# A change to a kernel

A Trainium2 kernel in raw Bass. Each change is traced through the code before it is run; then its result is given, and at the end why.

## The inputs

From the reference program:

~~~python
kernel_name = 'mk_macaron_d4_jaxref_r8_278f67'
~~~

The reference program's inputs, by name, type and shape:

~~~text
L0_attn_x: float32 [1, 2048, 128]
L0_attn_Wq: float32 [128, 1024]
L0_attn_Wk: float32 [128, 256]
L0_attn_Wv: float32 [128, 256]
L0_attn_Wconv: float32 [1536, 4]
L0_attn_Wa: float32 [128, 16]
L0_attn_Walpha: float32 [128, 16]
L0_attn_Wb: float32 [128, 4]
L0_attn_A_log: float32 [16]
L0_attn_dt_bias: float32 [16]
L0_attn_norm_w: float32 [64]
L0_attn_Wo: float32 [1024, 128]
L0_ffn_router_w: float32 [8, 128]
L0_ffn_router_b: float32 [8]
L0_ffn_expert_w: float32 [8, 128, 128]
L0_ffn_expert_b: float32 [8, 128]
L1_attn_W_in: float32 [128, 384]
L1_attn_b_in: float32 [384]
L1_attn_W_out: float32 [128, 128]
L1_attn_b_out: float32 [128]
L1_ffn_rw1: float32 [128, 128]
L1_ffn_rb1: float32 [128]
L1_ffn_rw2: float32 [128, 8]
L1_ffn_rb2: float32 [8]
L1_ffn_we1: float32 [8, 128, 512]
L1_ffn_be1: float32 [8, 512]
L1_ffn_we2: float32 [8, 512, 128]
L1_ffn_be2: float32 [8, 128]
L2_attn_guidance_trajectories: float32 [64, 128]
L2_ffn_router_gate: float32 [8, 128]
L2_ffn_w_gate: float32 [8, 512, 128]
L2_ffn_router_up: float32 [8, 128]
L2_ffn_w_up: float32 [8, 512, 128]
L2_ffn_router_down: float32 [8, 512]
L2_ffn_w_down: float32 [8, 128, 512]
L3_attn_a: float32 [128]
L3_attn_b: float32 [128]
L3_attn_w_out: float32 [128, 128]
L3_attn_b_out: float32 [128]
L3_ffn_router_w: float32 [128, 16]
L3_ffn_wg_r: float32 [16, 128, 32]
L3_ffn_wu_r: float32 [16, 128, 32]
L3_ffn_wd_r: float32 [16, 32, 128]
L3_ffn_wg_s: float32 [2, 128, 64]
L3_ffn_wu_s: float32 [2, 128, 64]
L3_ffn_wd_s: float32 [2, 64, 128]
~~~

## The kernel

This version passes the check below. Parts that the changes do not touch are left out, as marked.

~~~python
import numpy as np
import concourse.bass as bass
from concourse import mybir
from contextlib import ExitStack
F32 = mybir.dt.float32
BF16 = mybir.dt.bfloat16
ACT = mybir.ActivationFunctionType
ALU = mybir.AluOpType
AX = mybir.AxisListType
P = 128
D = 128
T = 2048
TB = 512
NB = T // TB
TPB = TB // P
# ... lines 16 to 20 left out
        self.sem, self.start = sem, LEAD
    def at(self, n):
        return n + (self.start + 1)
class Later:
    def __init__(self, counter, by):
        self.counter, self.by, self.sem = counter, by, counter.sem
    def at(self, n):
        return self.counter.at(n + self.by)
# ... lines 29 to 34 left out
        self.bank = [psum[:, b * TB:(b + 1) * TB] for b in range(8)]
# ... lines 36 to 60 left out
class Norm:
    def __init__(self, k, st, xn, left=0, apart=False, variance_bank=1, early=False, later=0, centre_bank=0, ln="ln"):
        self.k, self.xn, self.left, self.early = k, xn, left, early
        self.bank0, self.bank1, self.ln = k.bank[centre_bank], k.bank[variance_bank], ln
        self.square, self.sd = st("ln_square", [P, TB]), st("ln_sd", [P, P])
# ... lines 66 to 68 left out
        self.variance = Later(k.counter(ln + "_variance"), later)
        self.deviation = Later(k.counter(ln + "_deviation"), later)
        self.inverted = Later(k.counter(ln + "_inverted"), later)
        self.spread = Later(k.counter(ln + "_spread"), later)
# ... lines 73 to 80 left out
    def pe_centre(self, pe, n):
        if self.early:
            pe.wait_ge(self.copied.sem, self.copied.at(n - 1))
        else:
            pe.wait_ge(self.normed.sem, self.normed.at(n - 1))
        pe.matmul(self.bank0[:, :], self.k.centre[:, :], self.k.x[:, bass.ts(n, TB)],
                  start=True, stop=True).then_inc(self.centred.sem, 1)
    def act_square(self, act, n):
        act.wait_ge(self.centred.sem, self.centred.at(n))
        act.activation(self.square[:, :], self.bank0[:, :], ACT.Square).then_inc(self.squared.sem, 1)
        copy = act.activation(self.here(n) if self.apart is None else self.apart[:, :], self.bank0[:, :], ACT.Copy)
        if self.early:
            copy.then_inc(self.copied.sem, 1)
    def pe_variance(self, pe, n):
        if self.early:
            pe.wait_ge(self.normed.sem, self.normed.at(n - 1))
        pe.wait_ge(self.squared.sem, self.squared.at(n))
        for j in range(TPB):
            mm = pe.matmul(self.bank1[32 * j:32 * j + 32, 0:P], self.k.mean[:, 0:32], self.square[:, j * P:(j + 1) * P],
                           start=True, stop=True)
        mm.then_inc(self.variance.sem, 1)
    def act_deviation(self, act, n):
        act.wait_ge(self.variance.sem, self.variance.at(n))
        act.activation(self.sd[:, :], self.bank1[:, 0:P], ACT.Sqrt,
                       bias=self.k.ln_eps[:, :]).then_inc(self.deviation.sem, 1)
    def dve_invert(self, dve, n):
        dve.wait_ge(self.deviation.sem, self.deviation.at(n))
        dve.reciprocal(self.sd[:, :], self.sd[:, :]).then_inc(self.inverted.sem, 1)
    def pe_spread(self, pe, n):
        pe.wait_ge(self.inverted.sem, self.inverted.at(n))
        for j in range(TPB):
            mm = pe.matmul(self.bank1[:, j * P:(j + 1) * P], self.k.ident[:, 32 * j:32 * j + 1].to_broadcast([P, P]),
                           self.sd[:, :], start=True, stop=True)
        mm.then_inc(self.spread.sem, 1)
    def dve_norm(self, dve, n, scale=None):
        dve.wait_ge(self.spread.sem, self.spread.at(n))
        here = self.here(n) if self.apart is None else self.xn[:, :]
        centred = here if self.apart is None else self.apart[:, :]
        if scale is None:
            last = dve.tensor_tensor(here, self.bank1[:, :], centred, ALU.mult)
        else:
            last = dve.scalar_tensor_tensor(here, self.bank1[:, :], scale, centred, ALU.mult, ALU.mult)
        last.then_inc(self.normed.sem, 1)
class Route:
    def __init__(self, k, st, name, experts, routers, topk, denominator, rows, bias=None, later=0, bank=1):
        self.k, self.E, self.R, self.topk, self.denominator, self.bias = k, experts, routers, topk, denominator, bias
        self.rows, self.bank1 = rows, k.bank[bank]
        W = self.W = experts * routers
        G = self.G = TPB * routers
# ... lines 130 to 164 left out
    def dve_choose(self, dve, n):
        k, E, G, W, g = self.k, self.E, self.G, self.W, self.by_group
# ... lines 167 to 196 left out
    def dve_weigh(self, dve, n):
        E, G, W, g = self.E, self.G, self.W, self.by_group
# ... lines 199 to 238 left out
class Ahead:
    def __init__(self, k, st, stage, w, loaded, xn=None, banks=(1,), later=NB, scratch=None, norm_later=NB, centre_bank=0, bank=1):
        self.k, self.stage, self.w, self.loaded, self.route = k, stage, w, loaded, None
        self.xn = k.xn if xn is None else xn
        self.norm = Norm(k, st, self.xn, variance_bank=banks[0], later=norm_later, early=(stage == "A1"),
                         centre_bank=centre_bank)
        self.second = Norm(k, st, self.xn, variance_bank=banks[1], later=norm_later, centre_bank=centre_bank) if len(banks) > 1 else None
        self.scale = w["b"] if stage == "A3" else None
# ... lines 247 to 254 left out
    def pe(self, pe, step, n=0):
        if step == "centre":
            self.norm.pe_centre(pe, n)
        elif step == "variance":
            self.norm.pe_variance(pe, n)
        elif step == "spread":
            self.norm.pe_spread(pe, n)
        elif self.route is None:
            return
        elif step == "hidden" and self.stage == "L1":
            pe.wait_ge(self.k.loaded, self.loaded)
            pe.wait_ge(self.norm.normed.sem, self.norm.normed.at(0))
            pe.matmul(self.k.bank[1][:, :], self.w["rw1"], self.xn[:, 0:TB], start=True, stop=True).then_inc(self.r_pre.sem, 1)
        elif step == "logits" and self.stage == "L1":
            pe.wait_ge(self.r_hid.sem, self.r_hid.at(0))
            pe.matmul(self.k.bank[1][0:8, :], self.w["rw2"], self.hidden[:, :], start=True, stop=True).then_inc(self.route.logits.sem, 1)
        elif step == "logits":
            pe.wait_ge(self.k.loaded, self.loaded)
            pe.wait_ge(self.norm.normed.sem, self.norm.normed.at(0))
            pe.matmul(self.route.bank1[0:self.route.W, :], self.w["router_gate_up" if self.stage == "L2" else "router"],
                      self.xn[:, 0:TB], start=True, stop=True).then_inc(self.route.logits.sem, 1)
        elif step == "by_token":
            self.route.pe_by_token(pe, 0)
        elif step == "turn":
            self.route.pe_turn_back(pe, 0)
    def act(self, act, step, n=0):
        if step == "square":
            self.norm.act_square(act, n)
        elif step == "deviation":
            self.norm.act_deviation(act, n)
        elif self.route is None:
            return
        elif step == "hidden" and self.stage == "L1":
            act.wait_ge(self.r_pre.sem, self.r_pre.at(0))
            act.activation(self.hidden[:, :], self.k.bank[1][:, :], ACT.Silu, bias=self.w["rb1"]).then_inc(self.r_hid.sem, 1)
        elif step == "logits":
            self.route.act_logits_out(act, 0)
        elif step == "exp":
            self.route.act_exp(act, 0)
        elif step == "rows":
            self.route.act_rows(act, 0)
    def dve(self, dve, step, n=0):
        if step == "invert":
            self.norm.dve_invert(dve, n)
        elif step == "norm":
            self.norm.dve_norm(dve, n, scale=self.scale)
        elif self.route is None:
            return
        elif step == "choose":
            self.route.dve_choose(dve, 0)
        elif step == "weigh":
            self.route.dve_weigh(dve, 0)
def two_ahead(eng, main, steps, route_step, norm_step, begun=False, norm_after=None, route_after=None):
    if not begun:
        for step in range(steps):
            norm_step(0, step)
        for step in range(steps):
# ... lines 312 to 314 left out
        for step in range(steps):
# ... lines 316 to 337 left out
def top1_ffn(k, w, loads=(), follows=None):
    nc, E = k.nc, 8
    with ExitStack() as s:
        st = lambda name, shape, dt=F32: s.enter_context(nc.sbuf_tensor(k.fresh(name), shape, dt))
        xn = k.xn
        rows = k.rows
        scaled = st("scaled", [P, 2, TB])
        norm = Norm(k, st, xn, variance_bank=5)
        route = Route(k, st, "route", E, 1, 1, "all", rows, bias=w["router_b"])
        spread, scale, used = (k.counter(x) for x in ("spread", "scaled", "expert_used"))
        y_ready, x_done = k.counter("y_ready"), k.counter("x_done")
# ... lines 349 to 351 left out
        ahead = follows(k, st, later=NB, banks=(5,)) if follows else None
        @block.tensor
        def _(pe):
            def logits(n):
# ... lines 356 to 394 left out
            def norm_after(step):
                ahead.pe(pe, {0: 'centre', 2: 'variance', 5: 'spread'}.get(step))
            def route_after(step):
                ahead.pe(pe, {0: 'hidden', 1: 'logits', 2: 'by_token', 7: 'turn'}.get(step))
            two_ahead(pe, expert, E, route_step, norm_step,
                      norm_after=norm_after if ahead else None, route_after=route_after if ahead else None)
        @block.scalar
        def _(act):
# ... lines 403 to 414 left out
            def norm_after(step):
                ahead.act(act, {0: 'square', 2: 'deviation'}.get(step))
            def route_after(step):
                ahead.act(act, {0: 'hidden', 1: 'logits', 4: 'exp', 7: 'rows'}.get(step))
            two_ahead(act, lambda n, e: None, E, route_step, norm_step,
                      norm_after=norm_after if ahead else None, route_after=route_after if ahead else None)
        @block.vector
        def _(dve):
# ... lines 423 to 439 left out
            def add_to_x(n):
                dve.wait_ge(y_ready.sem, y_ready.at(n))
                xb = k.x[:, bass.ts(n, TB)]
                dve.scalar_tensor_tensor(xb, bank_y[:, :], 0.5, xb, ALU.mult, ALU.add).then_inc(x_done.sem, 1)
            def norm_after(step):
                ahead.dve(dve, {4: 'invert', 6: 'norm'}.get(step))
            def route_after(step):
                ahead.dve(dve, {3: 'choose', 5: 'weigh'}.get(step))
            two_ahead(dve, expert, E, route_step, norm_step,
                      norm_after=norm_after if ahead else None, route_after=route_after if ahead else None)
# ... lines 450 to 452 left out
def top2_silu_ffn(k, w, loads=(), begun=False, follows=None):
    nc, E, C = k.nc, 8, 4
    with ExitStack() as s:
        st = lambda name, shape, dt=F32: s.enter_context(nc.sbuf_tensor(k.fresh(name), shape, dt))
        xn = k.xn
        rows = k.rows
# ... lines 459 to 462 left out
        norm = Norm(k, st, xn)
        route = Route(k, st, "route", E, 1, 2, "chosen", rows, bias=w["rb2"])
        spread, spread_out = k.counter("spread"), k.counter("spread_out")
        r_pre, r_hid = k.counter("router_pre"), k.counter("router_hidden")
        pre, act_done = k.counter("hidden_pre"), k.counter("hidden_done")
        y_ready, x_done = k.counter("y_ready"), k.counter("x_done")
        block = s.enter_context(nc.Block())
        load_meanwhile(k, block, loads)
        ahead = follows(k, st, later=NB) if follows else None
# ... lines 472 to 578 left out
        def _(dve):
# ... lines 580 to 587 left out
            def expert(n, e):
                xb = k.x[:, bass.ts(n, TB)]
# ... lines 590 to 597 left out
                dve.scalar_tensor_tensor(xb, weighted[:, :], 0.5, xb, ALU.mult,
                                         ALU.add).then_inc(x_done.sem, 1)
# ... lines 600 to 618 left out
def top2_linear_ffn(k, w, loads=(), begun=False, follows=None):
    nc, E, C = k.nc, 8, 4
    with ExitStack() as s:
        st = lambda name, shape, dt=F32: s.enter_context(nc.sbuf_tensor(k.fresh(name), shape, dt))
        xn = k.xn
        rows = k.rows
# ... lines 625 to 630 left out
        norm = Norm(k, st, xn)
        route = Route(k, st, "route", E, 2, 2, "chosen", rows)
        down_route = Route(k, st, "down_route", E, 1, 2, "chosen", down_rows)
        spread, scale = k.counter("spread"), k.counter("scaled")
# ... lines 635 to 637 left out
        y_ready, x_done = k.counter("y_ready"), k.counter("x_done")
        block = s.enter_context(nc.Block())
        load_meanwhile(k, block, loads)
        ahead = follows(k, st, later=0, banks=(1, 2)) if follows else None
# ... lines 642 to 644 left out
        def _(pe):
            def prepare(n, step):
# ... lines 647 to 655 left out
                elif step == 3:
                    pe.wait_ge(norm.normed.sem, norm.normed.at(n))
                    pe.matmul(k.bank[1][0:2 * E, :], w["router_gate_up"], xn[:, bass.ts(n, TB)],
                              start=True, stop=True).then_inc(route.logits.sem, 1)
# ... lines 660 to 663 left out
            def put_weights(n, i):
                pe.wait_ge(scale.sem, scale.at(n * (2 * E) + i - 2))
                if i == 0:
                    pe.wait_ge(route.rows_ready.sem, route.rows_ready.at(n))
                pe.matmul(k.bank[2 + i % 2][:, :], k.selector[2 * E][:, i, :], rows[:, bass.ts(n, TB)],
                          start=True, stop=True).then_inc(spread.sem, 1)
            def gate(n, h):
# ... lines 671 to 673 left out
                for e in range(h % 2 * 4, h % 2 * 4 + 4):
                    if c == 0:
                        pe.wait_ge(scale.sem, scale.at(n * (2 * E) + e))
# ... lines 677 to 682 left out
            def up(n, h):
                c = h // 2
                if h % 2 == 0:
                    pe.wait_ge(inter_ready.sem, inter_ready.at(n * C + c - 2))
                    if c < 2 and n > 1:
                        pe.wait_ge(x_done.sem, x_done.at((n - 2) * E + (E - 1)))
                for e in range(h % 2 * 4, h % 2 * 4 + 4):
                    if c == 0:
                        pe.wait_ge(scale.sem, scale.at(n * (2 * E) + (E + e)))
# ... lines 692 to 695 left out
            def down(n, e, during):
                pe.wait_ge(down_spread_out.sem, down_spread_out.at(n * E + e - 1))
                if e == 0:
                    pe.wait_ge(norm.normed.sem, norm.normed.at(min(during + 1, NB - 1)))
                    if ahead and during == NB - 1:
                        pe.wait_ge(ahead.second.normed.sem, ahead.second.normed.at(1))
# ... lines 702 to 705 left out
                pe.wait_ge(x_done.sem, x_done.at(n * E + e - 2))
# ... lines 707 to 710 left out
            def down_prepare(n, step):
                if step == 0:
# ... lines 713 to 720 left out
                    mm.then_inc(down_route.logits.sem, 1)
# ... lines 722 to 729 left out
            for n in range(NB):
# ... lines 731 to 745 left out
                for h in range(2 * C):
                    up(n, h)
                    if n == NB - 1 and ahead:
                        if h == 1:
                            pe.wait_ge(scale.sem, scale.at(NB * 2 * E - 1))
# ... lines 751 to 767 left out
        def _(act):
# ... lines 769 to 772 left out
            def down(n, e):
                act.wait_ge(down_spread.sem, down_spread.at(n * E + e))
                act.wait_ge(x_done.sem, x_done.at(n * E + e - 2))
                act.activation(weight[:, e % 2, :], k.bank[0][:, :], ACT.Copy).then_inc(down_spread_out.sem, 1)
# ... lines 777 to 828 left out
        def _(dve):
            def scale_input(n, i):
# ... lines 831 to 834 left out
                dve.wait_ge(spread.sem, spread.at(n * (2 * E) + i))
                dve.tensor_tensor(scaled[:, i, :], xn[:, bass.ts(n, TB)], k.bank[2 + i % 2][:, :],
                                  ALU.mult).then_inc(scale.sem, 1)
# ... lines 838 to 844 left out
            def down(n, e):
                xb = k.x[:, bass.ts(n, TB)]
# ... lines 847 to 851 left out
                dve.scalar_tensor_tensor(xb, weighted[:, :], 0.5, xb, ALU.mult, ALU.add).then_inc(x_done.sem, 1)
# ... lines 853 to 903 left out
def shared_routed_ffn(k, w, loads=(), begun=False, follows=None):
    nc, E, C = k.nc, 16, 4
    with ExitStack() as s:
        st = lambda name, shape, dt=F32: s.enter_context(nc.sbuf_tensor(k.fresh(name), shape, dt))
        xn = k.xn
        rows = k.rows
# ... lines 910 to 912 left out
        norm = Norm(k, st, xn, variance_bank=7)
        route = Route(k, st, "wide_route", E, 1, 2, "chosen+1e-9", rows)
        spread = k.counter("spread")
        gate_ready, up_ready, gate_silu, inter_ready = (
            k.counter(x) for x in ("gate_ready", "up_ready", "gate_silu", "inter_ready"))
        used, y_ready, x_done = k.counter("expert_used"), k.counter("y_ready"), k.counter("x_done")
# ... lines 919 to 922 left out
        ahead = follows(k, st, later=0, banks=(7,)) if follows else None
        @block.tensor
        def _(pe):
# ... lines 926 to 932 left out
            def route_step(n, step):
                if step == 0:
                    pe.wait_ge(norm.normed.sem, norm.normed.at(n))
                    pe.matmul(k.bank[1][0:E, :], w["router"], xn[:, bass.ts(n, TB)],
                              start=True, stop=True).then_inc(route.logits.sem, 1)
# ... lines 938 to 941 left out
            def gate_up(n, c):
# ... lines 943 to 949 left out
                if c < C:
                    pe.matmul(k.bank[2][:, :], k.chunk_selector[:, c, :], rows[:, bass.ts(n, TB)],
                              start=True, stop=True).then_inc(spread.sem, 1)
                pe.matmul(k.bank[6][:, :], w["up"][:, c, :], xn[:, bass.ts(n, TB)],
                          start=True, stop=True).then_inc(up_ready.sem, 1)
            def down(n, c):
                pe.wait_ge(inter_ready.sem, inter_ready.at(n * C1 + c))
                if c == 0:
                    pe.wait_ge(x_done.sem, x_done.at(n - 1))
# ... lines 959 to 961 left out
            def chunk(n, c):
                if c == C1:
                    return
                gate_up(n, c)
                if c > 0:
                    down(n, c - 1)
# ... lines 968 to 976 stand in the diff
                if step == 0:
                    norm.act_square(act, n)
                elif step == 1:
                    norm.act_deviation(act, n)
# ... lines 981 to 987 left out
            def chunk(n, c):
                if c == C1:
                    return
                i = n * C1 + c
                act.wait_ge(gate_ready.sem, gate_ready.at(i))
# ... lines 993 to 1001 stand in the diff
                if step == 2:
                    norm.dve_invert(dve, n)
                elif step == 4:
                    norm.dve_norm(dve, n)
# ... lines 1006 to 1010 left out
            def chunk(n, c):
                if c == C1:
                    return add_to_x(n)
# ... lines 1014 to 1017 left out
                if c < C:
                    dve.tensor_tensor(product[:, :], gated[:, c % 2, :], k.bank[6][:, :], ALU.mult)
                    dve.drain()
                    dve.wait_ge(spread.sem, spread.at(n * C + c))
# ... lines 1022 to 1024 left out
                    dve.tensor_tensor(hidden[:, c % 2, :], gated[:, c % 2, :], k.bank[6][:, :],
                                      ALU.mult).then_inc(inter_ready.sem, 1)
            def add_to_x(n):
                dve.wait_ge(used.sem, used.at(n * C1 + C))
# ... lines 1029 to 1103 stand in the diff
        st = Carve(k.big_upper)
        xn = st("xn", [P, NT, V])
        parts = st("parts", [P, NT, V + 1])
        mixed = st("mixed", [P, NT, V])
        columns = lambda name: st(name, [P, NT])
        var, rstd, mag_sq, mag, floor, inv, along, weight, blend, total = (columns(x) for x in (
            "variance", "rstd", "mag_square", "mag", "mag_floor", "mag_inverse", "dot_scale", "own_scale", "guide_scale", "total"))
# ... lines 1111 to 1113 left out
        guide_turned = junk_st("guide_turned", [P, G])
        guide_mean = junk_st("guide_mean", [G, 1])
        guide_size = junk_st("guide_size", [G, 1])
        guide_unit = junk_st("guide_unit", [G, P])
        guided = junk_st("guided", [G, NB, TB])
        names = ("win_guide_size", "win_guide_unit", "win_guide_turned", "win_guide_ready", "win_centred", "win_projected",
                 "win_deviation", "win_xn", "win_diffed", "win_mag", "win_parts", "win_dot_scale", "win_weight", "win_exp",
                 "win_values", "win_summed", "win_scaled", "win_mixed", "win_guided", "win_guided_out", "win_out", "win_done")
        (guide_sized, guide_united, guide_turn, guide_ready, centred, projected, deviation, xn_ready, diffed, mag_ready,
# ... lines 1123 to 1129 stand in the diff
            return b * TPB + t
        def of(t, b):
            return t[:, b * TPB:(b + 1) * TPB]
        @block.tensor
        def _(pe):
            def centre(b):
                pe.wait_ge(xn_ready.sem, xn_ready.at(b - 2))
                for t in range(TPB):
                    mm = pe.matmul(two_banks(b)[:, t, 0:P], k.x[:, tile(b, t) * P:(tile(b, t) + 1) * P], k.centre[:, :],
                                   start=True, stop=True)
                mm.then_inc(centred.sem, 1)
            def project(b):
                if b == 0:
                    pe.wait_ge(guide_ready.sem, guide_ready.at(0))
                pe.wait_ge(deviation.sem, deviation.at(b))
                for t in range(TPB):
                    mm = pe.matmul(two_banks(b)[:, t, P:V], k.x[:, tile(b, t) * P:(tile(b, t) + 1) * P], guide_turned[:, :],
                                   start=True, stop=True)
                mm.then_inc(projected.sem, 1)
            def differ(b):
                pe.wait_ge(xn_ready.sem, xn_ready.at(b))
                pe.wait_ge(parts_ready.sem, parts_ready.at(b - 2))
                for t in range(TPB):
                    i = tile(b, t)
                    mm = pe.matmul(two_banks(b, 2)[:, t, 0:V], w["step"], xn[:, i, :], start=True, stop=(i == 0))
                    if i > 0:
                        mm = pe.matmul(two_banks(b, 2)[:, t, 0:V], w["step_over"], xn[:, i - 1, :], start=False, stop=True)
                mm.then_inc(diffed.sem, 1)
            def window_sums(b):
                pe.wait_ge(values_ready.sem, values_ready.at(b))
                if b > 1:
                    pe.wait_ge(mixed_ready.sem, mixed_ready.at(b - 2))
                for t in range(TPB):
                    i = tile(b, t)
                    mm = pe.matmul(two_banks(b)[:, t, 0:V + 1], w["band_first"] if i == 0 else w["band"], parts[:, i, :],
                                   start=True, stop=(i == 0))
                    if i > 0:
                        mm = pe.matmul(two_banks(b)[:, t, 0:V + 1], w["band_over"], parts[:, i - 1, :], start=False, stop=True)
# ... lines 1168 to 1184 stand in the diff
            centre(1)
            pe.wait_ge(guide_united.sem, guide_united.at(0))
            pe.matmul(k.bank[4][:, 0:G], guide_unit[:, :], k.ident[0:G, 0:G], start=True, stop=True).then_inc(guide_turn.sem, 1)
            project(0)
            project(1)
            for b in range(NB):
                if b + 2 < NB:
                    centre(b + 2)
                differ(b)
                if b + 2 < NB:
# ... lines 1195 to 1218 stand in the diff
            act.drain()
            act.activation(guide_size[:, :], guide_size[:, :], ACT.Sqrt).then_inc(guide_sized.sem, 1)
            def deviate(b):
# ... lines 1222 to 1226 left out
                act.activation(of(rstd, b), of(var, b), ACT.Sqrt, scale=1.0 / D, bias=k.ln_eps[:, :]).then_inc(deviation.sem, 1)
# ... lines 1228 to 1234 left out
            def exponentials(b):
                for t in range(TPB):
                    i = tile(b, t)
                    last = act.activation(parts[:, i, P:V], parts[:, i, P:V], ACT.Exp, scale=along[:, i:i + 1],
                                          accum_out=total[:, i:i + 1])
                last.then_inc(exped.sem, 1)
            def mix(b):
                act.wait_ge(sum_ready.sem, sum_ready.at(b))
                for t in range(TPB):
                    i = tile(b, t)
                    last = act.activation(mixed[:, i, :], two_banks(b)[:, t, 0:V], ACT.Copy, scale=wsum[:, i:i + 1])
# ... lines 1246 to 1252 stand in the diff
                if b + 2 < NB:
                    deviate(b + 2)
                magnitude(b)
            act.drain()
            act.activation(parts[:, :, V:V + 1].rearrange("p t o -> p (t o)"), mag[:, :], ACT.Tanh, scale=2.0).then_inc(weight_ready.sem, 1)
            act.wait_ge(scale_ready.sem, scale_ready.at(0))
# ... lines 1259 to 1275 stand in the diff
            dve.drain()
            dve.tensor_scalar(guide_mean[:, :], guide_mean[:, :], -1.0 / D, None, ALU.mult)
            dve.wait_ge(guide_sized.sem, guide_sized.at(0))
# ... lines 1279 to 1284 left out
            dve.tensor_scalar(guide_unit[:, :], w["guide_rows"], guide_mean[:, :], guide_size[:, :],
                              ALU.add, ALU.mult).then_inc(guide_united.sem, 1)
            def normalise(b):
                dve.wait_ge(deviation.sem, deviation.at(b))
# ... lines 1289 to 1295 left out
            def keep_parts(b):
                dve.wait_ge(diffed.sem, diffed.at(b))
                dve.tensor_copy(parts[:, b * TPB:(b + 1) * TPB, 0:V], two_banks(b, 2)[:, :, 0:V]).then_inc(parts_ready.sem, 1)
            def values(b):
# ... lines 1300 to 1305 left out
                dve.scalar_tensor_tensor(of(blend, b), of(total, b), 0.4, parts[:, b * TPB:(b + 1) * TPB, V], ALU.mult, ALU.mult)
                dve.drain()
                for t in range(TPB):
                    i = tile(b, t)
                    last = dve.tensor_scalar(parts[:, i, P:V], parts[:, i, P:V], blend[:, i:i + 1], None, ALU.mult)
                last.then_inc(values_ready.sem, 1)
            def invert_sums(b):
                dve.wait_ge(summed.sem, summed.at(b))
                dve.tensor_scalar(of(wsum, b), two_banks(b)[:, :, V], 1e-8, None, ALU.max)
                dve.drain()
                dve.reciprocal(of(wsum, b), of(wsum, b)).then_inc(sum_ready.sem, 1)
# ... lines 1317 to 1323 stand in the diff
            normalise(1)
            for b in range(NB):
                keep_parts(b)
# ... lines 1327 to 1343 left out
            dve.scalar_tensor_tensor(weight[:, :], inv[:, :], 0.6, parts[:, :, V], ALU.mult, ALU.mult)
            dve.drain()
            for b in range(NB):
# ... lines 1347 to 1362 stand in the diff
    nc = k.nc
    HEADS, HD, GH = 16, 8, 4
    GROUPS, KT, QB = HEADS // GH, T // P, NB
# ... lines 1366 to 1374 left out
    with ExitStack() as s:
        st = lambda name, shape, dt=F32: s.enter_context(nc.sbuf_tensor(k.fresh(name), shape, dt))
# ... lines 1377 to 1387 left out
        norm = Norm(k, early, xn, early=True)
# ... lines 1389 to 1420 left out
        ahead = follows(k, Carve(k.first[:, 0:T // 2]), later=0, scratch=Carve(k.first[:, T:])) if follows else None
# ... lines 1422 to 1427 left out
        with nc.Block() as block:
            @block.sync
            def _(sp):
# ... lines 1431 to 1486 left out
                def spread_inverse(i):
# ... lines 1488 to 1492 left out
                    for h in range(GH):
                        sp.dma_start(by_sum[32 * h:32 * h + HD, :],
                                     inverse_rows[h:h + 1, :].to_broadcast([HD, TB])).then_inc(inverse_back.sem, 16)
# ... lines 1496 to 1584 left out
            def _(pe):
# ... lines 1586 to 1655 left out
                def project(i, before):
                    pe.wait_ge(normalised.sem, normalised.at(i))
                    pe.wait_ge(row_max.sem, row_max.at(before))
                    pe.matmul(k.bank[7][:, :], w["out"][:, i // QB * D:(i // QB + 1) * D], sums[:, i % 2, :],
                              start=True, stop=True).then_inc(y_ready.sem, 1)
# ... lines 1661 to 1679 left out
                for i in range(STEPS):
                    for m in range(TILES_OF):
# ... lines 1682 to 1688 left out
                        if h == 2:
                            if kt == PROJECT_AT + 1 and more:
                                if i > 0:
                                    pe.wait_ge(x_done.sem, x_done.at(i - 1))
# ... lines 1693 to 1771 left out
            def _(dve):
# ... lines 1773 to 1787 left out
                def invert(i):
                    dve.wait_ge(sums_dealt.sem, dma(sums_dealt, i + 1))
                    dve.reciprocal(inverse[:, :], inverse[:, :]).then_inc(inverted.sem, 1)
                def add_to_x(i):
                    dve.wait_ge(y_ready.sem, y_ready.at(i))
                    xb = k.x[:, i % QB * TB:(i % QB + 1) * TB]
                    if i // QB < GROUPS - 1:
                        last = dve.tensor_tensor(xb, k.bank[7][:, :], xb, ALU.add)
                    else:
                        last = dve.scalar_tensor_tensor(xb, k.bank[7][:, :], w["out_bias"], xb, ALU.add, ALU.add)
                    last.then_inc(x_done.sem, 1)
# ... lines 1799 to 1834 left out
CH = 128
NCH = T // CH
# ... lines 1837 to 1842 left out
GATES = 40
def project_and_convolve(k, w, scratch, by_head):
    nc = k.nc
    TILES, KTILE = 12, 8
    st = Carve(k.big_high)
    xn = st("xn", [P, 3 + TB])
    norm = Norm(k, st, xn[:, 3:], apart=True)
# ... lines 1850 to 1865 left out
    banks = [k.bank[b] for b in (2, 3)]
# ... lines 1867 to 1881 left out
    with nc.Block() as block:
# ... lines 1883 to 1931 left out
        def _(act):
            def copy(n, j):
# ... lines 1934 to 1940 left out
                act.activation(acc[:, s, :], banks[s][:, :], ACT.Copy,
                               scale=w["conv"][:, 4 * j + 3:4 * j + 4]).then_inc(copied.sem, 1)
# ... lines 1943 to 2082 left out
def run_chunks(k, w, scratch, by_head):
    nc = k.nc
    G, R, HD, PAIRS = 4, 4, 64, 2
    since_rows, step_rows = by_head
    st = Carve(k.big_high)
# ... lines 2088 to 2092 left out
    decay = [k.probs[:, b * 2048:(b + 1) * 2048].rearrange("p (g r t) -> p g r t", g=G, r=R) for b in range(2)]
# ... lines 2094 to 2110 left out
     o_turned, oT_ready, y_ready, x_done) = (k.counter(n) for n in names)
# ... lines 2112 to 2123 left out
    with nc.Block() as block:
# ... lines 2125 to 2157 left out
        def _(pe):
# ... lines 2159 to 2231 left out
            def project(c):
                pe.wait_ge(oT_ready.sem, oT_ready.at(c * 2 + 1))
                for i in range(8):
                    mm = pe.matmul(k.bank[7][:, 0:CH], w["out"][:, i, :], oT[:, i, :], start=(i == 0), stop=(i == 7))
                mm.then_inc(y_ready.sem, 1)
# ... lines 2237 to 2268 left out
        def _(act):
# ... lines 2270 to 2283 left out
            def deviation(c):
                act.wait_ge(var_ready.sem, var_ready.at(c))
                act.activation(o_var[:, :, :, :], o_var[:, :, :, :], ACT.Sqrt).then_inc(sd_ready.sem, 1)
            def oT_copies(c):
                act.wait_ge(y_ready.sem, y_ready.at(c - 1))
                for p in range(PAIRS):
                    act.wait_ge(o_turned.sem, o_turned.at(c * 2 + p))
                    act.activation(flat(oT[:, 4 * p:4 * p + 4, :]), k.bank[7 - p][:, :], ACT.Copy,
                                   scale=w["norm_w"]).then_inc(oT_ready.sem, 1)
# ... lines 2293 to 2353 left out
        def _(dve):
            def scan_decays(c, b, gs):
                dve.wait_ge(steps_here.sem, all_of(steps_here, c))
                dve.wait_ge(kd_ready.sem, kd_ready.at(c * 2 - 3))
                for g in gs:
                    dve.tensor_tensor_scan(flat(decay[b][:, g, :, :]), steps[b][:, g, :], flat(own_step[:, :, :]), 0.0,
                                           ALU.mult, ALU.add).then_inc(decay_made.sem, 1)
            def mask_scores(c, b, u):
                if u == 0:
                    dve.drain()
                for g in range(G):
# ... lines 2365 to 2368 left out
                    dve.scalar_tensor_tensor(flat(scores[(b + u) % 2][:, g, :, :]), k.bank[g][:, :], gates[b][:, 20 + g:21 + g],
                                             flat(decay[b][:, g, :, :]), ALU.mult, ALU.mult).then_inc(masked.sem, 1)
            def next_x(c, b, u):
                for p in range(PAIRS):
                    dve.wait_ge(u_made.sem, u_made.at(c * 6 + (2 * u + p)))
                    dve.scalar_tensor_tensor(flat(x_new[:, p, :, :]), k.bank[4 + p][:, :], -0.25,
                                             flat(qkv[b][:, 4 * p:4 * p + 4, :]), ALU.mult, ALU.add).then_inc(x_ready.sem, 1)
# ... lines 2376 to 2387 left out
            def add_state(c, b):
                for p in range(PAIRS):
# ... lines 2390 to 2392 left out
                    add = k.bank[7 - p][:, :].rearrange("q (r v f) -> q r v f", r=R, v=2)
                    for half, rows in enumerate(halves):
                        dve.tensor_tensor(new[rows, :, half, :], add[rows, :, 0, :], new[rows, :, half, :], ALU.add)
                    dve.tensor_tensor(new[:, :, 2, :], add[:, :, 1, :], new[:, :, 2, :], ALU.add).then_inc(state_ready.sem, 1)
            def variance(c):
# ... lines 2398 to 2407 left out
                dve.tensor_scalar(o_var[:, :, :, :], o_var[:, :, :, :], 1e-6, None, ALU.add).then_inc(var_ready.sem, 1)
# ... lines 2409 to 2417 left out
            def add_to_x(c):
                dve.wait_ge(y_ready.sem, y_ready.at(c))
                xb = k.x[:, bass.ts(c, CH)]
                dve.tensor_tensor(xb, k.bank[7][:, 0:CH], xb, ALU.add).then_inc(x_done.sem, 1)
# ... lines 2422 to 2583 left out
    where, at = {}, 0
# ... lines 2585 to 2589 left out
        rows, a, b = where[name]
# ... lines 2591 to 2598 left out
def build(nc, dram, where, x_in, x_out, stages=STAGES):
    with ExitStack() as stack:
# ... lines 2601 to 2605 left out
        second = k.sbuf("w_gates_or_A1_or_A2", [P, max(NCH * GATES, width["A1"], width["A2"])])
        resident.update(A0=first[:, 0:width["A0"]], L3=first[:, 0:width["L3"]],
                        A3=first[:, width["L3"]:width["L3"] + width["A3"]],
                        A1=second[:, 0:width["A1"]], A2=second[:, 0:width["A2"]])
# ... lines 2610 to 2627 left out
        k.centre, k.mean, k.ident, k.ln_eps = (piece("const", n) for n in ("centre", "mean", "ident", "ln_eps"))
# ... lines 2629 to 2635 left out
        k.rows = k.sbuf("rows", [P, T], BF16)
# ... lines 2637 to 2679 left out
        L0 = {n: piece("L0", n) for n in where["L0"]}
        L0["expert_w"] = L0["expert_w"].rearrange("d (e o) -> d e o", o=D)
        L1 = {n: piece("L1", n) for n in where["L1"]}
        L1["we1"] = L1["we1"].rearrange("d (e c h) -> d e c h", c=4, h=P)
        L1["we2"] = L1["we2"].rearrange("h (e c d) -> h e c d", c=4, d=D)
        L2 = {n: piece("L2", n) for n in where["L2"]}
# ... lines 2686 to 2689 left out
        L3 = {n: piece("L3", n) for n in where["L3"]}
# ... lines 2691 to 2697 left out
        A1 = {n: piece("A1", n) for n in where["A1"]}
# ... lines 2699 to 2702 left out
        A3 = {n: piece("A3", n) for n in where["A3"]}
        A2 = {n: piece("A2", n) for n in where["A2"]}
        load = lambda *groups: [(resident[g][:, :], dram[g]) for g in groups]
        weights = {"L0": L0, "A0": A0, "L1": L1, "A1": A1, "L2": L2, "A2": A2, "L3": L3, "A3": A3}
        normed_to = {"A1": k.xn[:, :], "A3": k.big_upper[:, 0:T]}
        def next_one(name):
            return lambda kit, st, **more: Ahead(kit, st, name, weights[name], 16 * kit.loads, xn=normed_to.get(name), **more)
        begun = False
# ... lines 2711 to 2717 stand in the diff
            elif name == "A0":
                gated_kernel_attention(k, A0, scratch0, by_head0)
            elif name == "L1":
                top2_silu_ffn(k, L1, loads, begun, follows)
            elif name == "A1":
                softmax_attention(k, A1, scratch, follows)
# ... lines 2724 to 2734 stand in the diff
            def _(sp):
                sp.dma_start(x_out, k.x[:, :]).then_inc(stored, 16)
                sp.wait_ge(stored, 16)
# ... lines 2738 to 2749 left out
~~~

## The check

Each version is built for the chip and then run in the instruction-level simulator with its race detector on. The run must end, and the outputs must be finite and agree with the reference within bounds. A version can fail by a data race, a semaphore race, a deadlock, NaN or inf, wrong values, a read of memory that it has not written, or a refusal by the build. The simulator fills memory that was never written with NaN and refuses most reads of bytes that still belong to an earlier tile.

## Change 1, to the kernel above

~~~diff
--- before.py
+++ after.py
@@ -968,9 +968,19 @@
                 if c == C:
                     down(n, C)
             def norm_after(step):
-                ahead.pe(pe, {0: 'centre', 1: 'variance', 3: 'spread'}.get(step))
+                if step == 3:
+                    ahead.pe(pe, "centre", 1)
+                elif step == 4:
+                    ahead.pe(pe, "variance", 1)
+                else:
+                    ahead.pe(pe, ("centre", "variance", "spread")[step])
+            def route_after(step):
+                if step == 0:
+                    ahead.pe(pe, "spread", 1)
+                elif step < 4:
+                    ahead.pe(pe, (None, "centre", "variance", "spread")[step], 2)
             two_ahead(pe, chunk, C1, route_step, norm_step, begun=begun,
-                      norm_after=norm_after if ahead else None)
+                      norm_after=norm_after if ahead else None, route_after=route_after if ahead else None)
         @block.scalar
         def _(act):
             def norm_step(n, step):
@@ -993,9 +1003,11 @@
                 act.wait_ge(inter_ready.sem, inter_ready.at(i - (1 if c == 0 else 2)))
                 act.activation(gated[:, c % 2, :], k.bank[4 + c % 2][:, :], ACT.Silu).then_inc(gate_silu.sem, 1)
             def norm_after(step):
-                ahead.act(act, {0: 'square', 1: 'deviation'}.get(step))
+                ahead.act(act, {0: "square", 1: "deviation", 3: "square", 4: "deviation"}.get(step), step // 3)
+            def route_after(step):
+                ahead.act(act, {1: "square", 2: "deviation"}.get(step), 2)
             two_ahead(act, chunk, C1, route_step, norm_step, begun=begun,
-                      norm_after=norm_after if ahead else None)
+                      norm_after=norm_after if ahead else None, route_after=route_after if ahead else None)
         @block.vector
         def _(dve):
             def norm_step(n, step):
@@ -1029,75 +1041,99 @@
                 xb = k.x[:, bass.ts(n, TB)]
                 dve.scalar_tensor_tensor(xb, bank_y[:, :], 0.5, xb, ALU.mult, ALU.add).then_inc(x_done.sem, 1)
             def norm_after(step):
-                ahead.dve(dve, {2: 'invert', 4: 'norm'}.get(step))
+                ahead.dve(dve, {1: "invert", 2: "norm", 4: "invert"}.get(step), step // 3)
+            def route_after(step):
+                if step == 0:
+                    ahead.dve(dve, "norm", 1)
+                ahead.dve(dve, {2: "invert", 3: "norm"}.get(step), 2)
             two_ahead(dve, chunk, C1, route_step, norm_step, begun=begun,
-                      norm_after=norm_after if ahead else None)
+                      norm_after=norm_after if ahead else None, route_after=route_after if ahead else None)
     norm.passed()
     route.passed()
     k.passed({"spread": NB * C, "gate_ready": NB * C1, "up_ready": NB * C1, "gate_silu": NB * C1,
               "inter_ready": NB * C1, "expert_used": NB * C1, "x_done": NB})
-def scan_attention(k, w, begun=False):
+def scan_attention(k, w, follows):
     nc = k.nc
     with ExitStack() as s:
         st = Carve(k.big_upper)
         driven = st("driven", [P, T])
         y = st("y", [P, T + 1])
         decay = st("decay", [P, 1])
-        norm = Norm(k, st, driven)
+        norm = Norm(k, st, driven, variance_bank=5)
         tanh_done, scanned = k.counter("scan_input"), k.counter("scanned")
         y_ready, x_done = k.counter("y_ready"), k.counter("x_done")
         block = s.enter_context(nc.Block())
+        ahead = follows(k, st, later=0, banks=(7, 7), centre_bank=3)
         @block.tensor
         def _(pe):
             def project(n):
                 pe.wait_ge(scanned.sem, scanned.at(n))
-                pe.wait_ge(x_done.sem, x_done.at(n - 1))
-                pe.matmul(k.bank[2][:, :], w["w_out"], y[:, bass.ds(n * TB + 1, TB)],
+                pe.wait_ge(x_done.sem, x_done.at(n - 2))
+                pe.matmul(k.bank[2 + n % 2 * 4][:, :], w["w_out"], y[:, n * TB + 1:(n + 1) * TB + 1],
                           start=True, stop=True).then_inc(y_ready.sem, 1)
-            if not begun:
-                norm.pe_centre(pe, 0)
-                norm.pe_variance(pe, 0)
-                norm.pe_spread(pe, 0)
-            with pe.Fori(0, NB - 1) as n:
-                norm.pe_centre(pe, n + 1)
-                norm.pe_variance(pe, n + 1)
-                norm.pe_spread(pe, n + 1)
-                project(n)
-            project(NB - 1)
+            norm.pe_centre(pe, 3)
+            project(0)
+            norm.pe_variance(pe, 3)
+            project(1)
+            pe.wait_ge(x_done.sem, x_done.at(0))
+            ahead.pe(pe, "centre")
+            norm.pe_spread(pe, 3)
+            project(2)
+            ahead.pe(pe, "variance")
+            ahead.pe(pe, "spread")
+            project(3)
+            ahead.pe(pe, "logits")
+            ahead.pe(pe, "by_token")
+            ahead.second.pe_centre(pe, 1)
+            ahead.second.pe_variance(pe, 1)
+            ahead.second.pe_spread(pe, 1)
+            ahead.pe(pe, "turn")
         @block.scalar
         def _(act):
             act.activation(decay[:, :], w["a"], ACT.Tanh).then_inc(tanh_done.sem, 1)
             act.preload_act_table_set("sqrt_and_others")
-            with act.Fori(1 if begun else 0, NB) as n:
-                norm.act_square(act, n)
-                norm.act_deviation(act, n)
+            norm.act_square(act, 3)
+            norm.act_deviation(act, 3)
+            ahead.act(act, "square")
+            ahead.act(act, "deviation")
+            ahead.act(act, "logits")
+            ahead.second.act_square(act, 1)
+            ahead.second.act_deviation(act, 1)
+            ahead.act(act, "exp")
+            ahead.act(act, "rows")
         @block.vector
         def _(dve):
-            dve.memset(y[:, 0:1], 0.0)
-            dve.wait_ge(tanh_done.sem, tanh_done.at(0))
-            if not begun:
-                norm.dve_invert(dve, 0)
-                norm.dve_norm(dve, 0, scale=w["b"])
             def scan(n):
                 dve.drain()
-                dve.tensor_tensor_scan(y[:, bass.ds(n * TB + 1, TB)], decay[:, 0:1].to_broadcast([P, TB]),
-                                       driven[:, bass.ts(n, TB)], y[:, bass.ds(n * TB, 1)],
+                dve.tensor_tensor_scan(y[:, n * TB + 1:(n + 1) * TB + 1], decay[:, 0:1].to_broadcast([P, TB]),
+                                       driven[:, n * TB:(n + 1) * TB], y[:, n * TB:n * TB + 1],
                                        ALU.mult, ALU.add).then_inc(scanned.sem, 1)
             def add_to_x(n):
                 dve.wait_ge(y_ready.sem, y_ready.at(n))
-                xb = k.x[:, bass.ts(n, TB)]
-                dve.scalar_tensor_tensor(xb, k.bank[2][:, :], w["b_out"], xb, ALU.add,
+                xb = k.x[:, n * TB:(n + 1) * TB]
+                dve.scalar_tensor_tensor(xb, k.bank[2 + n % 2 * 4][:, :], w["b_out"], xb, ALU.add,
                                          ALU.add).then_inc(x_done.sem, 1)
-            with dve.Fori(0, NB - 1) as n:
-                norm.dve_invert(dve, n + 1)
-                scan(n)
-                norm.dve_norm(dve, n + 1, scale=w["b"])
-                add_to_x(n)
-            scan(NB - 1)
-            add_to_x(NB - 1)
+            dve.memset(y[:, 0:1], 0.0)
+            dve.wait_ge(tanh_done.sem, tanh_done.at(0))
+            scan(0)
+            scan(1)
+            add_to_x(0)
+            norm.dve_invert(dve, 3)
+            add_to_x(1)
+            scan(2)
+            norm.dve_norm(dve, 3, scale=w["b"])
+            scan(3)
+            ahead.dve(dve, "invert")
+            ahead.dve(dve, "norm")
+            add_to_x(2)
+            add_to_x(3)
+            ahead.dve(dve, "choose")
+            ahead.second.dve_invert(dve, 1)
+            ahead.dve(dve, "weigh")
+            ahead.second.dve_norm(dve, 1)
     norm.passed()
     k.passed({"scan_input": 1, "scanned": NB, "y_ready": NB, "x_done": NB})
-def window_attention(k, w, follows=None):
+def window_attention(k, w):
     nc, G, NT = k.nc, 64, T // P
     V = P + G
     with ExitStack() as s:
@@ -1123,7 +1159,6 @@
          parts_ready, scale_ready, weight_ready, exped, values_ready, summed, sum_ready, mixed_ready, guided_made, guided_out,
          out_ready, done) = (k.counter(x) for x in names)
         block = s.enter_context(nc.Block())
-        ahead = follows(k, st, later=0, norm_later=0, banks=(7,), centre_bank=6, bank=7)
         def two_banks(b, at=0):
             return k.two_banks[at + b % 2].rearrange("p (t c) -> p t c", t=TPB)
         def tile(b, t):
@@ -1168,17 +1203,17 @@
                 mm.then_inc(summed.sem, 1)
             def turn(b):
                 pe.wait_ge(mixed_ready.sem, mixed_ready.at(b))
-                pe.wait_ge(guided_out.sem, guided_out.at(b - 1))
+                pe.wait_ge(guided_out.sem, guided_out.at(b - 2))
                 for t in range(TPB):
-                    mm = pe.matmul(k.bank[5][0:G, t * P:(t + 1) * P], mixed[:, tile(b, t), P:V], k.ident[:, :],
+                    mm = pe.matmul(k.bank[5 + b % 2 * 2][0:G, t * P:(t + 1) * P], mixed[:, tile(b, t), P:V], k.ident[:, :],
                                    start=True, stop=True)
                 mm.then_inc(guided_made.sem, 1)
             def add_up(b):
                 pe.wait_ge(guided_out.sem, guided_out.at(b))
-                pe.wait_ge(done.sem, done.at(b - 1))
-                pe.matmul(k.bank[4][:, :], w["guide_rows"], guided[:, b, :], start=True, stop=False)
+                pe.wait_ge(done.sem, done.at(b - 2))
+                pe.matmul(k.bank[4 + b % 2 * 2][:, :], w["guide_rows"], guided[:, b, :], start=True, stop=False)
                 for t in range(TPB):
-                    mm = pe.matmul(k.bank[4][:, t * P:(t + 1) * P], mixed[:, tile(b, t), 0:P], k.ident[:, :],
+                    mm = pe.matmul(k.bank[4 + b % 2 * 2][:, t * P:(t + 1) * P], mixed[:, tile(b, t), 0:P], k.ident[:, :],
                                    start=False, stop=(t == TPB - 1))
                 mm.then_inc(out_ready.sem, 1)
             centre(0)
@@ -1195,24 +1230,13 @@
                     project(b + 2)
             pe.wait_ge(parts_ready.sem, parts_ready.at(NB - 1))
             window_sums(0)
-            window_sums(1)
-            turn(0)
-            window_sums(2)
-            add_up(0)
-            turn(1)
-            pe.wait_ge(done.sem, done.at(0))
-            ahead.pe(pe, "centre")
-            window_sums(3)
-            add_up(1)
-            turn(2)
-            ahead.pe(pe, "variance")
-            add_up(2)
-            ahead.pe(pe, "spread")
-            turn(3)
-            ahead.pe(pe, "logits")
-            add_up(3)
-            ahead.pe(pe, "by_token")
-            ahead.pe(pe, "turn")
+            for b in range(NB):
+                if b + 1 < NB:
+                    window_sums(b + 1)
+                turn(b)
+                if b > 0:
+                    add_up(b - 1)
+            add_up(NB - 1)
         @block.scalar
         def _(act):
             act.activation(guide_unit[:, :], w["guide_rows"], ACT.Square, accum_out=guide_size[:, :])
@@ -1246,7 +1270,7 @@
                 last.then_inc(mixed_ready.sem, 1)
             def guide_out(b):
                 act.wait_ge(guided_made.sem, guided_made.at(b))
-                act.activation(guided[:, b, :], k.bank[5][0:G, :], ACT.Copy).then_inc(guided_out.sem, 1)
+                act.activation(guided[:, b, :], k.bank[5 + b % 2 * 2][0:G, :], ACT.Copy).then_inc(guided_out.sem, 1)
             deviate(0)
             deviate(1)
             for b in range(NB):
@@ -1259,17 +1283,10 @@
             for b in range(NB):
                 exponentials(b)
             mix(0)
-            mix(1)
-            guide_out(0)
-            mix(2)
-            guide_out(1)
-            ahead.act(act, "square")
-            mix(3)
-            guide_out(2)
-            ahead.act(act, "deviation")
-            guide_out(3)
-            for step in ("logits", "exp", "rows"):
-                ahead.act(act, step)
+            for b in range(NB):
+                if b + 1 < NB:
+                    mix(b + 1)
+                guide_out(b)
         @block.vector
         def _(dve):
             dve.tensor_reduce(guide_mean[:, :], w["guide_rows"], AX.X, ALU.add)
@@ -1317,7 +1334,7 @@
             def add_to_x(b):
                 dve.wait_ge(out_ready.sem, out_ready.at(b))
                 xb = k.x[:, b * TB:(b + 1) * TB]
-                dve.tensor_tensor(xb, k.bank[4][:, :], xb, ALU.add).then_inc(done.sem, 1)
+                dve.tensor_tensor(xb, k.bank[4 + b % 2 * 2][:, :], xb, ALU.add).then_inc(done.sem, 1)
             dve.wait_ge(guide_turn.sem, guide_turn.at(0))
             dve.tensor_copy(guide_turned[:, :], k.bank[4][:, 0:G]).then_inc(guide_ready.sem, 1)
             normalise(0)
@@ -1347,16 +1364,10 @@
                 values(b)
                 if b > 1:
                     invert_sums(b - 2)
-            invert_sums(2)
-            add_to_x(0)
-            invert_sums(3)
-            add_to_x(1)
-            ahead.dve(dve, "invert")
-            add_to_x(2)
-            ahead.dve(dve, "norm")
-            add_to_x(3)
-            ahead.dve(dve, "choose")
-            ahead.dve(dve, "weigh")
+            invert_sums(NB - 2)
+            invert_sums(NB - 1)
+            for b in range(NB):
+                add_to_x(b)
     once = ("win_guide_size", "win_guide_unit", "win_guide_turned", "win_guide_ready", "win_dot_scale", "win_weight")
     k.passed({x: 1 if x in once else NB for x in names})
 def softmax_attention(k, w, scratch, follows=None):
@@ -2711,7 +2722,7 @@
         for i, (name, groups) in enumerate(stages):
             loads = load(*groups)
             after = stages[i + 1][0] if i + 1 < len(stages) else None
-            hosts = {"L0": ("L1",), "L1": ("A1", "L2"), "A1": ("L1",), "L2": ("L3",), "A2": ("L2",), "L3": ("A3",)}
+            hosts = {"L0": ("L1",), "L1": ("A1", "L2"), "A1": ("L1",), "L2": ("L3",), "A3": ("L3",), "L3": ("A3",)}
             follows = next_one(after) if after in hosts.get(name, ()) else None
             if name == "L0":
                 top1_ffn(k, L0, loads, follows)
@@ -2724,11 +2735,11 @@
             elif name == "L2":
                 top2_linear_ffn(k, L2, loads, begun, follows)
             elif name == "A2":
-                window_attention(k, A2, follows)
+                window_attention(k, A2)
             elif name == "L3":
                 shared_routed_ffn(k, L3, loads, begun, follows)
             elif name == "A3":
-                scan_attention(k, A3, begun)
+                scan_attention(k, A3, follows)
             begun = follows is not None
         with nc.Block() as block:
             @block.sync
~~~

### Trace

1. Hunks in order.
 - L3 tensor queue: `norm_after` and a new `route_after` issue the following A3 norm for n = 0, 1, 2 (banks 0 and 7, `ln_*` semaphores).
 - L3 scalar and vector queues: matching squares, deviations, inverts and norms, writing `big_upper` blocks 0 to 2.
 - `scan_attention`: takes `follows`; own norm moves to variance bank 5; an `Ahead` for L3 gets `banks=(7, 7), centre_bank=3`; all three queues are unrolled; only norm 3 is done here; projections alternate banks 2 and 6.
 - `window_attention`: `Ahead` removed; `turn` alternates banks 5 and 7, `add_up` banks 4 and 6; waits loosen from b - 1 to b - 2.
 - `build`: host A2 to L2 removed, A3 to L3 added, call arguments changed.

2. L3 queues, with `C1` steps per block. The bodies of `two_ahead` that place the two hooks are left out; the names and uses suggest blocks 2 and 3. The tensor order is centre 0, variance 0, spread 0, centre 1, variance 1, spread 1, centre 2, variance 2, spread 2. The scalar order is square 0, deviation 0, square 1, deviation 1, square 2, deviation 2. The vector order is invert 0, norm 0, invert 1, norm 1, invert 2, norm 2. Does any wait point forward? Centre 1 waits `self.normed.at(n - 1)`, met by norm 0, whose spread 0 the tensor queue has already issued. Centre 2 waits norm 1, whose spread 1 was issued one step before. No such cycle here.

3. Is x final when centre reads it? If the hooks are in blocks 2 and 3, `down(n, 0)` waits `x_done.at(n - 1)`: centre 0 follows the `down` of block 1, and centre 1 at step 3 follows `down(2, 0)`. Centre 2 at step 1 of block 3 follows `down(3, 0)` if the main step precedes the hook; that placement is left out. The buffers `ln_square`, `ln_sd` and banks 0 and 7 are reused only after the preceding `normed`, since each centre waits it.

4. Counts handed to A3. L3's own norm accounts for NB = 4 increments of each `ln_*` semaphore that it raises. The ahead norm, with `norm_later=NB` by default, makes three more. The body of `norm.passed()` is left out; the kernel's scheme of starting a stage with earlier work already counted takes off NB and leaves 3. So A3 begins with `ln_normed` and `ln_spread` at three increments past the lead, and norm 3 takes each to 4. That agrees with `norm.pe_centre(pe, 3)`, which waits `normed.at(2)`, that is three increments.

5. Who wrote the inputs of the first scans? `driven` is the first T columns carved from `k.big_upper`, and `normed_to` names `k.big_upper[:, 0:T]` for A3. Blocks 0 to 2 were written in L3 under that storage. `scan(0)` and `scan(1)` therefore need no norm in A3. `y[:, 0:1]` is set by the `memset`, and each scan has a `dve.drain()` before it, so the carried column is ordered on the vector queue.

6. A3 tensor queue by hand.
 - `norm.pe_centre(pe, 3)` passes with three `normed` increments.
 - `project(0)` waits scan 0 and writes bank 2.
 - `norm.pe_variance(pe, 3)` waits the square from the scalar queue, which waits centre 3. It passes.
 - `project(1)` waits scan 1 and writes bank 6.
 - `pe.wait_ge(x_done.sem, x_done.at(0))` is met by `add_to_x(0)`.
 - `ahead.pe(pe, "centre")` calls `self.norm.pe_centre(pe, 0)` on the L3 ahead norm. Only after this comes `norm.pe_spread(pe, 3)`.

7. What does that ahead centre wait for? `early=(stage == "A1")` is false for L3, so the branch is `pe.wait_ge(self.normed.sem, self.normed.at(n - 1))`. The A3 call passes `later=0`, which goes to the route, and leaves `norm_later` at its default NB. The `Norm` call in `Ahead` passes no `ln`, so it shares the "ln" counters with A3's own norm. With the shift of 4, `normed.at(-1)` is `counter.at(3)`: four increments, the fourth being A3's own `dve_norm(3)`.

8. Could `normed` lack the shift, its defining line being left out? The printed neighbours variance, deviation, inverted and spread are all `Later(..., later)`. `Ahead` waits `self.norm.normed.at(0)` before logits. In a host that has already counted four norms, that wait would hold nothing back without the shift. The shift therefore follows from how the passing code uses the counter. The removed A2 host passed `norm_later=0`, since it owned no norm of its own; A3 does own one.

9. Can the fourth `normed` arrive? The vector queue runs `add_to_x(0)`, `norm.dve_invert(dve, 3)`, `add_to_x(1)`, `scan(2)`, then `norm.dve_norm(dve, 3, scale=w["b"])`. The last begins with `dve.wait_ge(self.spread.sem, self.spread.at(n))`, needing four `spread` increments against three present. The fourth is the increment on the last matmul of `norm.pe_spread(pe, 3)`, which stands behind the blocked ahead centre on the tensor queue. The Trainium skill's architecture overview states that each engine has its own instruction stream and that engines meet only through semaphores, and its tensor page keeps matmuls in program order. Nothing else in A3 raises `ln_normed`. The tensor queue waits the vector queue's norm 3, which waits the tensor queue's spread 3: a closed cycle.

10. Does the separate `centre_bank=3` avoid it? It moves the ahead centre out of bank 0, but the wait counts `normed`, not a bank. The cycle stays.

11. Remaining places. In A2, `turn(b)` reuses its bank after `guided_out.at(b - 2)`, matching the two-bank alternation; `add_up(b)` does likewise with `done.at(b - 2)`. Whether `two_banks` overlaps banks 4 to 7 late in that stage sits in left-out lines, though `differ` results are copied before `window_sums(0)` by the `parts_ready` wait on NB - 1. The second L2 now starts with `begun` false, whose path is partly left out. A3's `project` waits `x_done.at(n - 2)`, enough for its two banks.

12. Weighing. The A2 loosening and the L3 tail show no fault on printed lines. The A3 cycle does not depend on timing and is met on every schedule: the tensor queue stops at the ahead centre, the vector queue at norm 3, and the scalar queue at the ahead square. The forecast is a deadlock in the A3 stage.

Verdict before the run: it deadlocks (chance of passing: 4 in 100).

### Result

The version deadlocked.

~~~text
DeadlockException: Deadlock detected!
simulate(): machine quiescent with 36 timeline(s) still parked — deadlock:
  core 0 I-21302: parked on SemWait { wait: SyncWait { sync_type: semaphore, id: 107, ant_name: Some("ln_normed"), wait_mode: sem_ge_imm, wait_value: Some(44), wait_reg: None }, receive_overhead_ns: 29 }
  core 0 I-21359: parked on SemWait { wait: SyncWait { sync_type: semaphore, id: 100, ant_name: Some("ln_centred"), wait_mode: sem_ge_imm, wait_value: Some(45), wait_reg: None }, receive_overhead_ns: 8 }
[cut]
~~~

## Trying a fix

Step 9 found this cycle. The first parked wait wants `ln_normed` 44, the fourth norm's count of steps 7 and 9; the second wants `ln_centred` 45, the ahead square behind that centre. The rest is cut. A repair must issue `norm.pe_spread(pe, 3)` before the ahead centre.

~~~diff
--- before.py
+++ after.py
@@ -1076,7 +1076,7 @@
             norm.pe_variance(pe, 3)
             project(1)
+            norm.pe_spread(pe, 3)
             pe.wait_ge(x_done.sem, x_done.at(0))
             ahead.pe(pe, "centre")
-            norm.pe_spread(pe, 3)
             project(2)
             ahead.pe(pe, "variance")
~~~

Spread 3 now needs only invert 3, which follows `add_to_x(0)` and needs no later tensor work. Norm 3 then needs `project(1)` and scan 2, both reachable, and releases the ahead centre. Counts and banks do not change. The later ahead steps show no forward wait on printed lines. Left-out route waits, the hand-over of two norms to L3 and the second L2 starting unbegun could hide another fault, but none is visible. Chance of passing: 85 in 100.

The patched version passed the check.

The run confirms that issuing spread 3 first ends the deadlock, and no further fault showed behind it in the simulator; the patched version was not run on a chip. The patch cures the fault with one move and gives up no part of the change: the ahead centre already had to follow norm 3. That a repair "must" move spread 3 says too much: counting the `normed` of the ahead norms on a semaphore of its own, with its shift and the hand-over to L3 changed to match, would also remove this wait (not run). The forecast's open points, left-out route waits, L3's hand-over and the unbegun L2, passed only as part of the whole run.

## Why change 1 failed

The rule comes from the code's waits and from the Trainium skill's statement that each engine has its own instruction stream and that engines meet only through semaphores: no instruction may wait for an increment that depends on one behind it in its own queue. Before the change A3 hosted no ahead norm, and its tensor queue issued each `norm.pe_spread` directly after that block's variance. A chip would hang too, by the same waits (not run).

The trace in hindsight. The forecast was right. Steps 7 and 9 decided it: the shifted count of four in `normed.at(-1)`, and spread 3 behind the blocked centre. One sentence of step 9 is false: `ln_normed` is also raised in A3 by `ahead.dve(dve, "norm")` and `ahead.second.dve_norm(dve, 1)`, since the ahead norms share the "ln" counters; both stand behind norm 3 on the vector queue, so the cycle holds all the same. The parked `ln_normed` wait settles step 8, which inferred the shift of `normed` because its defining line is left out. Steps 2 and 3 rested on the omitted body of `two_ahead` for where the hooks run, and step 4 on the omitted `norm.passed()`. Step 11 left the A2 banks and the second L2 open; the patched version keeps both as they were and passes in the simulator.

To carry over. When a following stage's work is hoisted into a stage that shares its semaphores, turn each hoisted wait into the host's own increments, and check that no instruction needed for those increments stands later on the same queue.
